# A change to a kernel

A Trainium2 kernel in raw Bass. Each change is traced through the code before it is run; then its result is given, and at the end why.

## The inputs

From the reference program:

~~~python
kernel_name = 'mk_adj_seq_d1_adj_512_87d4fe'
~~~

The reference program's inputs, by name, type and shape:

~~~text
x: float32 [8192, 512]
adj: int32 [8192, 8192]
L0_gnn_W: float32 [512, 64]
L0_gnn_a: float32 [128, 1]
L0_gnn_fc_w: float32 [512, 64]
L0_gnn_fc_b: float32 [512]
L0_gnn_ln1_g: float32 [512]
L0_gnn_ln1_b: float32 [512]
L0_gnn_ln2_g: float32 [512]
L0_gnn_ln2_b: float32 [512]
L0_gnn_fc1_w: float32 [1024, 512]
L0_gnn_fc1_b: float32 [1024]
L0_gnn_fc2_w: float32 [512, 1024]
L0_gnn_fc2_b: float32 [512]
~~~

## The kernel

This version passes the check below. Parts that the changes do not touch are left out, as marked.

~~~python
from contextlib import ExitStack
import numpy as np
import concourse.bass as bass
from concourse import mybir
ALU = mybir.AluOpType
ACT = mybir.ActivationFunctionType
AX_X = mybir.AxisListType.X
F32 = mybir.dt.float32
F32R = mybir.dt.float32r
BF16 = mybir.dt.bfloat16
I32 = mybir.dt.int32
P = 128
N = 8192
D = 512
F = D // 8
FE = F + 2
HID = 2 * D
SLOPE = 0.2
EPS = 1e-5
KT = D // P
HT = HID // P
NT = N // P
BLK = 512
NB = N // BLK
TB = BLK // P
PAIR = 2
NQ = NT // PAIR
RA = 4
RM = 2
RX = 4
SUB = 256
NS = BLK // SUB
TS = SUB // P
GROUP_CHAIN = 2
EPI_CHAIN = 6
MLP_CHAIN = 2
FC1_AT = (0, 0, 1, 2, 4, 6, 7, 9)
GELU_AT = (0, 1, 3, 6, 6, 9, 10, 11)
SPLIT_AT = (2, 4, 4, 7, 10, 11, 12, 13)
FC2_AT = (3, 6, 7, 9, 11, 11, 13, 14)
FC_AT = (5, 8)
X2_AT = (6, 9)
XN_AT = (6, 12)
XT_AT = (9, 12)
HI_AT = (10, 14)
LO_AT = (11, 15)
Y_AT = 15
STORE_AT = 5
LOAD_AT = 6
BIAS_AT = 6
HALF = NQ // NS
WT = NT // 4
WEIGHTS_AT = (0, 1, 3, 5)
STAGE1_AT = 10
BIAS_MM_AT = 13
FC1_PREP_AT = 14
STAGE2_AT = 22
FC2_PREP_AT = 23
ROWS_AT = 29
BIAS3_AT = 31
def gat_layer(nc, x, adj_tiles, w, w_t, a, fc_wt, fc_b, ln1_g, ln1_b, ln2_g, ln2_b,
              fc1_wt, fc1_b, fc2_wt, fc2_b, ident_in, out):
    ctx = ExitStack()
    with ctx:
        def sb(name, shape, dt):
            return ctx.enter_context(nc.sbuf_tensor(name, shape, dt))
        def bank(name):
            return ctx.enter_context(nc.psum_tensor(name, [P, 512], F32))
        def sem(name):
            return ctx.enter_context(nc.semaphore(name))
        def early(names, shape):
            with ExitStack() as own:
                return [own.enter_context(nc.sbuf_tensor(name, shape, F32))[:, :, :] for name in names]
        xin = early([f"xin{i}" for i in range(RX)], [P, TB, D])
        wpos = sb("wpos", [P, NT, 2 * F], F32R)
        wneg = sb("wneg", [P, NT, 2 * F], F32R)
        full = early(["full_pos", "full_neg"], [P, NT, F])
        fc1_hi = sb("fc1_hi", [P, KT, HID], F32R)
        fc1_lo = sb("fc1_lo", [P, KT, HID], F32R)
        fc2_hi = sb("fc2_hi", [P, HT, D], F32R)
        fc2_lo = sb("fc2_lo", [P, HT, D], F32R)
        mpos = sb("mpos", [P, RM, PAIR * BLK], F32R)
        mneg = sb("mneg", [P, RM, PAIR * BLK], F32R)
# ... lines 84 to 93 left out
        mean_wh = sb("mean_wh", [P, 1], F32)
        fc1_bias = sb("fc1_bias", [P, HT], F32)
        stats_2 = sb("stats_2", [P, 2, TB, 6], F32)
        mv_2 = sb("mv_2", [P, 2, TB, 2], F32)
# ... lines 98 to 101 left out
        KIB = 256
        arena = sb("arena", [P, 46 * KIB], F32)
        def part(start, kib):
            return arena[:, start * KIB:(start + kib) * KIB]
        stage = part(28, 16)
        stage1 = stage.rearrange("p (k n) -> p k n", k=KT)
        stage2 = stage.rearrange("p (k n) -> p k n", k=HT)
        ht = part(16, 8).rearrange("p (k n) -> p k n", k=KT)
        w_rows = part(24, 2)[0:F, :]
        wh_all = part(26, 16).rearrange("p (t f) -> p t f", t=NT)
        sact = part(24, 2)[0:NT, 0:3 * P].rearrange("p (c n) -> p c n", c=3)
        adj_ring = part(0, 16).bitcast(I32).rearrange("p (r n) -> p r n", r=RA)
        sign_ring = part(16, 4).bitcast(BF16).rearrange("p (r n) -> p r n", r=RM)
        s_bc = part(20, 4).rearrange("p (r n) -> p r n", r=2)
        a_bc = part(24, 2)
        c_bc = part(26, 2)
        comb = part(28, 2)
        x2 = [part(30 + 4 * i, 4).rearrange("p (t n) -> p t n", t=TS) for i in range(2)]
        xn = part(38, 2)
        tmp = xn
        gl = part(40, 2).rearrange("p (r n) -> p r n", r=2)
        fcb_bc = part(42, 2)
        tail3 = part(40, 1).bitcast(BF16)[0:3, :]
        bias3 = part(44, 1).bitcast(BF16)
        ones3 = part(45, 1).bitcast(BF16)[:, 0:P]
        small = part(42, 4)
        wsb = small[:, 0:KT * FE].rearrange("p (k f) -> p k f", k=KT)
        a2 = sb("a2", [F, 2], F32)
        g1 = sb("g1", [P, KT], F32)
        b1 = sb("b1", [P, KT], F32)
        g2 = sb("g2", [P, KT], F32)
        b2 = sb("b2", [P, KT], F32)
        fc1b = sb("fc1b", [P, HT], F32)
        small = small[:, 5 * NT:].rearrange("p (a n) -> p a n", n=NT)
        sd = small[:, 0:2, :]
        ac = small[:, 2:4, :]
        cols = small[:, 5:9, :]
        bd = small[:, 9:11, :]
        dmax = sb("dmax", [P, 3], F32)
        warm = sb("warm", [P, 2], F32)
        no_nb = sb("no_nb", [P, TB], F32)
        den1 = sb("den1", [P, TB], F32)
        rden = sb("rden", [P, TB], F32)
        sac_dram = nc.dram_tensor("sac_dram", (3, N), F32, kind="Internal").ap()
        banks = [bank(f"bank{i}") for i in range(8)]
        ps_t = banks[0:4]
        ps_wh = banks[4:6]
        ps_wa, ps_misc = banks[6:8]
        ps_dt, ps_dmax, _, ps_s = ps_t
        ps_pos, ps_neg, ps_den, ps_x = banks[0:4]
        ps_f = banks[4:6]
        ps_y = banks[6:8]
        consts_in = sem("consts_in")
        stage1_in = sem("stage1_in")
        stage2_in = sem("stage2_in")
        stage1_read = sem("stage1_read")
        stage2_read = sem("stage2_read")
        hi_copied = sem("hi_copied")
        full_made = sem("full_made")
        rows_in = sem("rows_in")
        carrier = sem("carrier")
        consts_set = sem("consts_set")
        prep_chain = sem("prep_chain")
        bias_mm = sem("bias_mm")
        xin_in = [sem(f"xin_in{i}") for i in range(RX)]
        xin_free = sem("xin_free")
        group_chain = sem("group_chain")
        var1 = sem("var1")
        rstd1 = sem("rstd1")
        xn1 = sem("xn1")
        xt1 = sem("xt1")
        h1 = sem("h1")
        wa_ps = sem("wa_ps")
        wa_sb = sem("wa_sb")
        wh_ps = sem("wh_ps")
        wh_sb = sem("wh_sb")
        dmax_part = sem("dmax_part")
        dmax_row = sem("dmax_row")
# ... lines 180 to 186 left out
        sact_sb = sem("sact_sb")
        sac_out = sem("sac_out")
        mean_ps = sem("mean_ps")
        split_chain = sem("split_chain")
# ... lines 191 to 210 left out
        xb_made = sem("xb_made")
        bias_chain = sem("bias_chain")
        bias3_made = sem("bias3_made")
        den_col = sem("den_col")
# ... lines 215 to 233 left out
        CONSTS = 11
        def has_store(ib, half):
            return not isinstance(ib, int) or 0 <= 2 * ib - 4 + half < 2 * NB - 2
        def blocks(eng, emit):
            emit(0, 0, True, ((False, False), (False, False)))
            emit(1, 1, True, ((False, True), (True, True)))
            with eng.Fori(1, NB // 2) as bi:
                emit(bi * 2, 0, True, ((True, True), (True, True)))
                emit(bi * 2 + 1, 1, True, ((True, True), (True, True)))
            emit(NB, 0, False, ((True, True), (True, True)))
            emit(NB + 1, 1, False, ((True, False), (False, False)))
        @block.sync
        def _(sp):
            xg = x.rearrange("(g t p) n -> g p t n", t=TB, p=P)
            sp.dma_start(xin[0], xg[0]).then_inc(xin_in[0], 16)
            for dst, src in ((ident[:, :], ident_in),
                             (wsb[:, :, 0:F], w.rearrange("(k p) n -> p k n", p=P)), (w_rows, w_t),
                             (a2[:, :], a),
                             (g1[:, :], ln1_g), (b1[:, :], ln1_b), (g2[:, :], ln2_g), (b2[:, :], ln2_b),
                             (fc1b[:, :], fc1_b),
                             (fcw2[0:F, :], fc_wt), (fcw2[F:P, :], fc_wt)):
                sp.dma_start(dst, src).then_inc(consts_in, 16)
# ... lines 256 to 263 left out
            def load_adj(ib, q):
                sp.wait_ge(signed, ib * NQ + (q + 1))
                sp.dma_start(adj_ring[:, q % RA, :],
                             adj_tiles[bass.ds(ib, 1), q].rearrange("b p n -> (b p) n")
                             ).then_inc(adj_in[q % RA], 16)
            for q in range(RA):
                load_adj(0, q)
            sp.wait_ge(sact_sb, 1)
            sp.dma_start(sac_dram[0].rearrange("(t p) -> t p", p=P), sact[:, 0, :]).then_inc(sac_out, 16)
            sp.wait_ge(sac_out, 16)
            sp.dma_start(s_bc[:, 0, :], sac_dram[0:1, 0:BLK].broadcast_to([P, BLK])).then_inc(s_in[0], 16)
            sp.wait_ge(sact_sb, 3)
            for c in range(1, 3):
                sp.dma_start(sac_dram[c].rearrange("(t p) -> t p", p=P), sact[:, c, :]).then_inc(sac_out, 16)
            xs = x.rearrange("(n t p) d -> n p t d", t=TS, p=P)
            os_ = out.rearrange("(n t p) d -> n p t d", t=TS, p=P)
            def block_sp(ib, par, attn, steps):
                first = isinstance(ib, int) and ib == 0
                for q in range(NQ):
                    half, c = divmod(q, HALF)
                    back, front = steps[half]
                    n = 2 * ib - 3 + half
                    if attn and not (first and q < RA):
                        load_adj(ib, q)
                    if first and q == STAGE1_AT:
                        sp.wait_ge(weights_made, NT // WT)
                        sp.wait_ge(mean_ps, 1)
                        sp.dma_start(stage1, fc1_wt.rearrange("(k p) n -> p k n", p=P)).then_inc(stage1_in, 16)
                    if first and q == STAGE2_AT:
                        sp.wait_ge(stage1_read, 1)
                        sp.dma_start(stage2, fc2_wt.rearrange("(k p) n -> p k n", p=P)).then_inc(stage2_in, 16)
                    if first and q == ROWS_AT:
                        sp.wait_ge(stage2_read, 1)
                        sp.dma_start(fcb_bc, fc_b.broadcast_to([P, D])).then_inc(rows_in, 16)
                        sp.dma_start(xn[0:3, :], fc2_b.broadcast_to([3, D])).then_inc(rows_in, 16)
                    if attn and q == 3 * HALF // 4:
                        if first:
                            sp.wait_ge(sac_out, 48)
                        sp.wait_ge(ac_free, ib + 1)
                        for k, dst in ((1, a_bc), (2, c_bc)):
                            sp.dma_start(dst, sac_dram[k:k + 1, bass.ds(ib * BLK, BLK)]
                                         .broadcast_to([P, BLK])).then_inc(ac_in, 16)
                        sp.wait_ge(s_free, ib + 1)
                        nxt = (ib + 1) % NB
                        sp.dma_start(s_bc[:, 1 - par, :], sac_dram[0:1, bass.ds(nxt * BLK, BLK)]
                                     .broadcast_to([P, BLK])).then_inc(s_in[1 - par], 16)
                    odd = half % 2
                    if c == STORE_AT and has_store(ib, half):
                        sp.wait_ge(y_made, n * TS + TS)
                        sp.sem_inc(carrier, 1)
                        sp.dma_start(os_[bass.ds(n - 1, 1)].rearrange("n p t d -> (n p) t d"), x2[odd]
                                     ).then_inc(out_done[odd], 16)
                    if c == LOAD_AT and front:
                        if has_store(ib, half):
                            sp.wait_ge(out_done[odd], (ib - 1) * 16)
                            sp.sem_inc(carrier, 1)
# ... lines 320 to 329 left out
        def _(pool):
            pool.memset(warm[:, :], 0.0).then_inc(consts_set, 1)
            pool.memset(ones[:, :], 1.0).then_inc(consts_set, 1)
            pool.memset(minus_half[:, :], -0.5).then_inc(consts_set, 1)
            pool.wait_ge(consts_set, 4)
            with pool.Fori(0, NB // 2) as gi:
                for par in range(2):
                    pool.wait_ge(var1, gi * 2 + (par + 1))
                    pool.tensor_tensor(rstd_2[:, par, :], var_eps[:, :], minus_half[:, :], ALU.pow
                                       ).then_inc(rstd1, 1)
            pool.wait_ge(wh_sb, 2 * NB + 4)
            pool.wait_ge(exps_set, 2)
            for p in range(NT // WT):
                for c in range(2):
                    tiles = slice(p * WT, (p + 1) * WT)
                    pool.tensor_tensor(full[c][:, tiles, :], wh_all[:, tiles, :],
                                       bd[:, c, tiles].unsqueeze(2).broadcast_to([P, WT, F]), ALU.mult
                                       ).then_inc(full_made, 1)
            pool.wait_ge(prep_chain, 6)
            pool.tensor_tensor(fc1_lo[:, :, :], stage1, fc1_hi[:, :, :].bitcast(F32), ALU.subtract
                               ).then_inc(stage1_read, 1)
            pool.wait_ge(prep_chain, 7)
            pool.tensor_tensor(fc2_lo[:, :, :], stage2, fc2_hi[:, :, :].bitcast(F32), ALU.subtract
                               ).then_inc(stage2_read, 1)
            def block_pool(ib, par, attn, steps):
                for half in range(NS):
                    back, front = steps[half]
                    n = 2 * ib - 3 + half
                    odd = half % 2
                    for c in range(HALF):
                        if front and c == BIAS_AT:
                            if isinstance(ib, int) and ib == 1:
                                pool.wait_ge(rows_in, 32)
                            pool.wait_ge(x_in[odd], ib * 16)
                            for t in range(TS):
                                pool.tensor_tensor(x2[odd][:, t, :], x2[odd][:, t, :], fcb_bc, ALU.add
                                                   ).then_inc(xb_made, 1)
                        for t in range(TS):
                            if front and c == X2_AT[t]:
                                pool.wait_ge(var2, n * TS + (TS + t + 1))
                                pool.tensor_tensor(rstd[:, t:t + 1], var_eps[:, t:t + 1],
                                                   minus_half[:, t:t + 1], ALU.pow).then_inc(rstd2, 1)
                        for h in range(HT):
                            if back and c == SPLIT_AT[h]:
                                pool.wait_ge(mhi_made, n * HT + (h + 1))
                                pool.tensor_tensor(m_lo[:, h % 2, :], gl[:, h % 2, :],
                                                   m_hi[:, h % 2, :].bitcast(F32), ALU.subtract
                                                   ).then_inc(m_made, 1)
            blocks(pool, block_pool)
        @block.scalar
        def _(act):
# ... lines 381 to 387 left out
            def keep(g, par):
                act.wait_ge(wh_ps, g + 1)
                src = ps_wh[par][:, 0:TB * FE].rearrange("p (t c) -> p t c", c=FE)
                act.copy(wh_all[:, bass.ds(g * TB, TB), :], src[:, :, 0:F]).then_inc(wh_sb, 1)
                act.copy(sd[:, :, bass.ds(g * TB, TB)], src[:, :, F:FE].rearrange("p t c -> p c t")
                         ).then_inc(wh_sb, 1)
            def project_act(g, par):
                for k in range(KT):
                    act.wait_ge(xt1, g * KT + (k + 1))
                    act.activation(ht[:, k, :], ps_t[k][:, :], ACT.Identity, bias=b1[:, k:k + 1],
                                   scale=g1[:, k:k + 1]).then_inc(h1, 1)
                    if k == 1 and not (isinstance(g, int) and g == 0):
                        keep(g - 1, 1 - par)
            for g in range(2):
# ... lines 402 to 416 left out
            def high_weights(p):
                tiles = slice(p * WT, (p + 1) * WT)
                for c, wdst in enumerate((wpos, wneg)):
                    act.wait_ge(full_made, 2 * p + c + 1)
                    act.copy(wdst[:, tiles, 0:F], full[c][:, tiles, :]).then_inc(hi_copied, 1)
            def block_act(ib, par, attn, steps):
                act.activation(warm[:, 1:2], warm[:, 0:1], ACT.Gelu)
                for q in range(NQ):
# ... lines 425 to 429 left out
                    if attn:
                        act.wait_ge(signed, ib * NQ + (q + (RA + 1)))
                        act.wait_ge(masks_free, ib * NQ + (q + 1))
                        src = sign_ring[:, q % RM, :]
                        act.activation(mpos[:, q % RM, :], src, ACT.Relu, scale=2.0).then_inc(masks, 1)
                        act.activation(mneg[:, q % RM, :], src, ACT.Relu, scale=-2.0).then_inc(masks, 1)
                    for h in range(HT):
                        if back and c == GELU_AT[h]:
                            act.wait_ge(f_ps, n * HT + (h + 2))
                            act.wait_ge(m_made, n * HT + (h + 1))
                            act.activation(gl[:, h % 2, :], ps_f[h % 2][:, 0:SUB], ACT.Gelu,
                                           bias=fc1_bias[:, h:h + 1]).then_inc(gelu_made, 1)
                    for t in range(TS):
                        if front and c == HI_AT[t]:
                            act.wait_ge(xt2, n * TS + (TS + t + 2))
                            if t == 0:
                                act.wait_ge(f_ps, n * HT + (HT + 1))
                            act.copy(h2_hi[:, :, t * P:(t + 1) * P],
                                     ps_x[:, :].rearrange("p (k n) -> p k n", k=KT)).then_inc(h2hi_made, 1)
            blocks(act, block_act)
        @block.vector
        def _(dve):
# ... lines 452 to 460 left out
            def group_stats(g, turn, par):
                base = g * GROUP_CHAIN
                dve.wait_ge(xin_in[par], turn * 16 + 16)
                for t in range(TB):
                    ins = dve.bn_stats(stats_2[:, par % 2, t, :], xin[par][:, t, :])
                ins.then_inc(group_chain, 1)
                dve.wait_ge(group_chain, base + 1)
                dve.sem_inc(carrier, 1)
                for t in range(TB):
                    ins = dve.bn_aggr(mv_2[:, par % 2, t, :], stats_2[:, par % 2, t, :])
                ins.then_inc(group_chain, 1)
                dve.wait_ge(group_chain, base + 2)
                dve.wait_ge(rstd1, g + 1)
                dve.tensor_scalar(var_eps[:, :], mv_2[:, par % 2, :, 1], EPS, None, ALU.add).then_inc(var1, 1)
            def group_rows(g, par):
                dve.wait_ge(rstd1, g + 2)
                for t in range(TB):
                    ins = dve.tensor_scalar(xin[par][:, t, :], xin[par][:, t, :], mv_2[:, par % 2, t, 0:1],
                                            rstd_2[:, par % 2, t:t + 1], ALU.subtract, ALU.mult)
                ins.then_inc(xn1, 1)
            group_stats(0, 0, 0)
            with dve.Fori(0, NB // RX - 1) as gi:
# ... lines 483 to 491 left out
            dve.tensor_reduce(dmax[:, 0:1], sd[:, 1, :], AX_X, ALU.max).then_inc(dmax_part, 1)
            dve.tensor_scalar(negd[:, :], sd[:, 1, :], -1.0, None, ALU.mult).then_inc(split_chain, 1)
            dve.memset(ps_den[:, :], 0.0).then_inc(split_chain, 1)
            dve.wait_ge(dmax_row, 1)
# ... lines 496 to 498 left out
            dve.wait_ge(dmax_all, 1)
            dve.tensor_scalar(cols[:, 0, :], sd[:, 1, :], dmax[:, 2:3], None, ALU.subtract).then_inc(cols_set, 1)
            dve.tensor_scalar(cols[:, 1, :], sd[:, 0, :], dmax[:, 2:3], 0.0, ALU.add, ALU.min).then_inc(cols_set, 1)
            dve.tensor_scalar(cols[:, 2, :], sd[:, 0, :], dmax[:, 2:3], 0.0, ALU.add, ALU.max).then_inc(cols_set, 1)
            dve.wait_ge(exps_set, 4)
            step = 2
            for i in range(3):
# ... lines 506 to 510 left out
                if i < 2:
                    for c, ddst in enumerate((den_pos, den_neg)):
                        src = bd[:, c, :] if i == 0 else cols[:, c, :]
                        dve.tensor_tensor(cols[:, c, :], src, ddst[:, :, i], ALU.subtract).then_inc(split_chain, 1)
                    step += 2
                    dve.wait_ge(split_chain, step)
            def low_weights(p):
                tiles = slice(p * WT, (p + 1) * WT)
                for c, wdst in enumerate((wpos, wneg)):
                    dve.wait_ge(hi_copied, 2 * p + c + 1)
                    dve.tensor_tensor(wdst[:, tiles, F:2 * F], full[c][:, tiles, :],
                                      wdst[:, tiles, 0:F].bitcast(F32), ALU.subtract).then_inc(low_made, 1)
                dve.wait_ge(low_made, 2 * p + 2)
                dve.sem_inc(weights_made, 1)
                if p == NT // WT - 1:
                    dve.wait_ge(mean_ps, 1)
                    dve.tensor_scalar(mean_wh[0:F, :], ps_wh[0][0:F, 0:1], 1.0 / N, None, ALU.mult
                                      ).then_inc(split_chain, 1)
                    dve.wait_ge(split_chain, step + 1)
            def prepare(q):
                if q == FC1_PREP_AT:
                    dve.wait_ge(bias_mm, 1)
                    dve.tensor_tensor(fc1_bias[:, :], ps_y[0][:, 0:HT], fc1b[:, :], ALU.add).then_inc(prep_chain, 1)
                    for k in range(KT):
                        dve.tensor_scalar(stage1[:, k, :], stage1[:, k, :], g2[:, k:k + 1], None, ALU.mult
                                          ).then_inc(prep_chain, 1)
                if q == FC1_PREP_AT + 2:
                    dve.wait_ge(prep_chain, 5)
                    dve.tensor_copy(fc1_hi[:, :, :], stage1).then_inc(prep_chain, 1)
                if q == FC2_PREP_AT:
                    dve.wait_ge(stage2_in, 16)
                    dve.tensor_copy(fc2_hi[:, :, :], stage2).then_inc(prep_chain, 1)
                if q == BIAS3_AT:
                    dve.wait_ge(rows_in, 32)
                    dve.memset(ones3, 1.0).then_inc(bias_chain, 1)
                    for p3 in range(3):
                        dve.tensor_copy(tail3, xn[0:3, :]).then_inc(bias_chain, 1)
                        dve.wait_ge(bias_chain, 1 + 3 * p3 + 1)
                        if p3 == 0:
                            dve.tensor_scalar(bias3[0:3, :], tail3, ident[0:3, 0:1], None, ALU.mult
                                              ).then_inc(bias_chain, 1)
                        else:
                            dve.scalar_tensor_tensor(out=bias3[0:3, :], in0=tail3, scalar=ident[0:3, p3:p3 + 1],
                                                     in1=bias3[0:3, :], op0=ALU.mult, op1=ALU.add
                                                     ).then_inc(bias_chain, 1)
                        dve.tensor_tensor(xn[0:3, :], xn[0:3, :], tail3, ALU.subtract).then_inc(bias_chain, 1)
                        dve.wait_ge(bias_chain, 1 + 3 * p3 + 3)
                    dve.sem_inc(bias3_made, 1)
            def s_loads(ib, par):
                if isinstance(ib, int):
                    return (ib // 2 + 1) * 16
                return (ib - par) * 8 + 16
            def sign(ib, par, q):
                dve.wait_ge(masks, ib * (2 * NQ) + (2 * q + 2))
                for u in range(PAIR):
                    j = PAIR * q + u
                    ins = dve.tensor_scalar(sign_ring[:, q % RM, u * BLK:(u + 1) * BLK], s_bc[:, par, :],
                                            negd[:, j:j + 1], 0.5, ALU.is_ge, ALU.subtract)
                ins.then_inc(sign_made, 1)
                if q == NQ - 1:
                    dve.wait_ge(sign_made, ib * NQ + NQ)
                    dve.sem_inc(s_free, 1)
            def mask_sign(ib, q):
                k = ib * NQ + q
                dve.wait_ge(sign_made, k + 1)
                dve.wait_ge(adj_in[q % RA], ib * (16 * NQ // RA) + 16 * (q // RA + 1))
                dve.scalar_tensor_tensor(out=sign_ring[:, q % RM, :], in0=adj_ring[:, q % RA, :], scalar=0.0,
                                         in1=sign_ring[:, q % RM, :], op0=ALU.is_gt, op1=ALU.mult
                                         ).then_inc(signed, 1)
            def epilogue(ib, q):
                e = ib * EPI_CHAIN
                if q == 0:
                    dve.wait_ge(attn_ps, ib + 1)
                    dve.wait_ge(ac_in, ib * 32 + 32)
                    dve.wait_ge(comb_free, ib + 1)
                    dve.tensor_tensor(comb, a_bc, ps_pos[:, :], ALU.mult).then_inc(epi_chain, 1)
                    dve.tensor_tensor(tmp, c_bc, ps_neg[:, :], ALU.mult).then_inc(epi_chain, 1)
                    dve.wait_ge(epi_chain, e + 1)
                    h = P // 2
                    dve.tensor_tensor(a_bc[0:h, :], a_bc[0:h, :], ps_den[0:h, :], ALU.mult).then_inc(den_parts, 1)
                    dve.tensor_tensor(a_bc[h:P, :], c_bc[h:P, :], ps_den[h:P, :], ALU.mult).then_inc(den_parts, 1)
                if q == 1:
                    dve.wait_ge(den_parts, ib * 2 + 2)
                    dve.sem_inc(attn_ps_free, 1)
                    dve.wait_ge(epi_chain, e + 2)
                    dve.tensor_tensor(comb, comb, tmp, ALU.add).then_inc(epi_chain, 1)
                if q == 3:
                    dve.wait_ge(den_col, ib + 1)
                    dve.tensor_scalar(no_nb[:, :], ps_x[:, 0:TB], 0.0, None, ALU.is_equal).then_inc(epi_chain, 1)
                    dve.wait_ge(epi_chain, e + 4)
                    dve.tensor_tensor(den1[:, :], no_nb[:, :], ps_x[:, 0:TB], ALU.add).then_inc(epi_chain, 1)
                    dve.wait_ge(epi_chain, e + 5)
                    dve.sem_inc(den_col_read, 1)
                    dve.reciprocal(rden[:, :], den1[:, :]).then_inc(epi_chain, 1)
                if q == 5:
                    dve.wait_ge(den_sum, ib + 1)
                    dve.tensor_scalar(c_bc, ps_x[:, :], 0.0, None, ALU.is_equal).then_inc(den_read, 1)
                    dve.wait_ge(den_read, ib + 1)
                    dve.wait_ge(epi_chain, e + 6)
                    dve.scalar_tensor_tensor(out=comb, in0=c_bc, scalar=mean_wh[:, 0:1], in1=comb,
                                             op0=ALU.mult, op1=ALU.add).then_inc(comb_made, 1)
                    dve.wait_ge(comb_made, ib + 1)
                    dve.sem_inc(ac_free, 1)
            def rows_and_stats(n, half, t):
# ... lines 615 to 618 left out
                dve.scalar_tensor_tensor(out=slot, in0=ps_x[:, :], scalar=rden[:, tile:tile + 1], in1=slot,
                                         op0=ALU.mult, op1=ALU.add).then_inc(x2_made, 1)
                dve.wait_ge(x2_made, n * TS + (t + 1))
                dve.bn_stats(stats[:, t, :], slot).then_inc(mlp_chain, 1)
# ... lines 623 to 625 left out
                dve.wait_ge(mlp_chain, c + 2)
                dve.tensor_scalar(var_eps[:, t:t + 1], mv[:, t, 1:2], EPS, None, ALU.add).then_inc(var2, 1)
            def normalise(n, half, t):
                dve.wait_ge(rstd2, n * TS + (t + 1))
                dve.wait_ge(xt2, n * TS + (t + 1))
                dve.tensor_scalar(xn, x2[half][:, t, :], mv[:, t, 0:1], rstd[:, t:t + 1],
                                  ALU.subtract, ALU.mult).then_inc(xn2, 1)
            def low_half(n, t):
                dve.wait_ge(h2hi_made, n * TS + (t + 1))
                cut = slice(t * P, (t + 1) * P)
                dve.tensor_tensor(h2_lo[:, :, cut], ps_x[:, :].rearrange("p (k n) -> p k n", k=KT),
                                  h2_hi[:, :, cut].bitcast(F32), ALU.subtract).then_inc(h2_made, 1)
            def gelu_high(n, h):
                dve.wait_ge(gelu_made, n * HT + (h + 3))
                dve.wait_ge(m_free, n * HT + (h + 1))
                dve.tensor_copy(m_hi[:, h % 2, :], gl[:, h % 2, :]).then_inc(mhi_made, 1)
            def finish_rows(n, half):
                dve.wait_ge(y_ps, n + 1)
                for t in range(TS):
                    slot = x2[1 - half][:, t, :]
                    dve.tensor_tensor(slot, ps_y[t][:, :], slot, ALU.add).then_inc(y_made, 1)
            def block_dve(ib, par, attn, steps):
                if attn:
                    dve.wait_ge(s_in[par], s_loads(ib, par))
# ... lines 650 to 678 left out
        def _(pe):
# ... lines 680 to 685 left out
            def transpose_group(g, par, k):
                if k == 0:
                    pe.wait_ge(xn1, g + 1)
                for t in range(TB):
                    ins = pe.transpose(ps_t[k][:, t * P:(t + 1) * P], xin[par][:, t, k * P:(k + 1) * P],
                                       ident[:, :])
                ins.then_inc(xt1, 1)
                if k == KT - 1:
                    pe.wait_ge(xt1, g * KT + KT)
                    pe.sem_inc(xin_free, 1)
            def project(g, par):
                pe.wait_ge(wh_sb, g * 2 + 2)
                for k in range(KT):
                    pe.wait_ge(h1, g * KT + (k + 1))
                    for t in range(TB):
                        ins = pe.matmul(ps_wh[par % 2][:, t * FE:(t + 1) * FE], ht[:, k, t * P:(t + 1) * P],
                                        wsb[:, k, :], start=(k == 0 and t == 0),
                                        stop=(k == KT - 1 and t == TB - 1))
                    if k == KT - 1:
                        ins.then_inc(wh_ps, 1)
                    if not (isinstance(g, int) and g == NB - 1):
                        transpose_group(g + 1, (par + 1) % RX, k)
            for k in range(KT):
                ins = pe.matmul(ps_wa[:, 2 * k:2 * k + 2], w_rows[:, k * P:(k + 1) * P], a2[:, :],
                                start=True, stop=True)
            ins.then_inc(wa_ps, 1)
            for k in range(KT):
                transpose_group(0, 0, k)
# ... lines 714 to 726 left out
            for t in range(NT):
                ins = pe.matmul(ps_wh[0][0:F, 0:1], wh_all[:, t, :], ones[:, 0:1], start=(t == 0), stop=(t == NT - 1))
            ins.then_inc(mean_ps, 1)
            pe.wait_ge(exps_set, 4)
            for c in range(2):
                ins = pe.transpose(ps_misc[0:NT, c * P:(c + 1) * P], ac[:, c, :], ident[:, :])
            ins.then_inc(ac_ps, 1)
            def attention(ib, q):
                pe.wait_ge(masks, ib * (2 * NQ) + (2 * q + 6))
                if isinstance(ib, int) and ib == 0 and q % (WT // PAIR) == 0:
                    pe.wait_ge(weights_made, q // (WT // PAIR) + 1)
# ... lines 738 to 745 left out
                for c, (m, dw) in enumerate(((mpos, den_pos), (mneg, den_neg))):
                    for u in range(PAIR):
# ... lines 748 to 750 left out
                        ins = pe.matmul(ps_den[o:o + 3, :], dw[:, j, :], half, start=(q == 0), stop=(q == NQ - 1),
                                        tile_position=(0, o))
                ins.then_inc(masks_free, 1)
                if q == NQ - 1:
                    pe.wait_ge(masks_free, ib * NQ + (NQ + RM))
                    pe.sem_inc(attn_ps, 1)
            def denominators(ib, q):
                if q == 1:
                    pe.wait_ge(den_parts, ib * 2 + 2)
                    for t in range(TB):
                        ins = pe.matmul(ps_x[:, t:t + 1], a_bc[:, t * P:(t + 1) * P], ones[:, 0:1],
                                        start=True, stop=True)
                    ins.then_inc(den_col, 1)
                if q == 3:
                    pe.wait_ge(den_col_read, ib + 1)
                    pe.matmul(ps_x[:, :], ones[:, :], a_bc, start=True, stop=True).then_inc(den_sum, 1)
            def fc(ib, n, half, t):
                pe.wait_ge(comb_made, ib + 1)
                if t > 0:
                    pe.wait_ge(x2_made, n * TS + t)
                c = (half * TS + t) * P
                pe.matmul(ps_x[:, :], comb[:, c:c + P], fcw2[:, :], start=True, stop=True).then_inc(fc_ps, 1)
                if half == NS - 1 and t == TS - 1:
                    pe.wait_ge(fc_ps, n * TS + TS)
                    pe.sem_inc(comb_free, 1)
            def transpose_rows(n, t):
                pe.wait_ge(xn2, n * TS + (t + 1))
                if t == 0:
                    pe.wait_ge(x2_made, n * TS + TS)
                pe.wait_ge(h2_made, n * TS + (t + 1))
                for k in range(KT):
                    ins = pe.transpose(ps_x[:, k * P:(k + 1) * P], xn[:, k * P:(k + 1) * P], ident[:, :])
                ins.then_inc(xt2, 1)
            def fc1(n, h):
                if h == 0:
                    pe.wait_ge(h2_made, n * TS + (TS + 1))
                pe.wait_ge(gelu_made, n * HT + (h + 1))
                cut = slice(h * P, (h + 1) * P)
                i = 0
                for wt, v in ((fc1_hi, h2_hi), (fc1_lo, h2_hi), (fc1_hi, h2_lo)):
                    for k in range(KT):
                        ins = pe.matmul(ps_f[h % 2][:, 0:SUB], wt[:, k, cut], v[:, k, :],
                                        start=(i == 0), stop=(i == 3 * KT - 1))
                        i += 1
                ins.then_inc(f_ps, 1)
            def fc2(ib, n, h):
                if h == 0:
                    pe.wait_ge(y_made, n * TS + TS)
                    if isinstance(ib, int) and ib == 1:
                        pe.wait_ge(bias3_made, 1)
                    for t in range(TS):
                        pe.matmul(ps_y[t][:, :], ones3[0:3, :], bias3[0:3, :], start=True, stop=False)
                pe.wait_ge(m_made, n * HT + (h + 3))
                for t in range(TS):
                    cut = slice(t * P, (t + 1) * P)
                    for i, (m, wt) in enumerate(((m_hi, fc2_hi), (m_hi, fc2_lo), (m_lo, fc2_hi))):
                        ins = pe.matmul(ps_y[t][:, :], m[:, h % 2, cut], wt[:, h, :],
                                        start=False, stop=(h == HT - 1 and i == 2))
                ins.then_inc(m_free, 1)
                if h == HT - 1:
                    pe.wait_ge(m_free, n * HT + (HT + 2))
                    pe.sem_inc(y_ps, 1)
            def block_pe(ib, par, attn, steps):
                for q in range(NQ):
                    half, c = divmod(q, HALF)
                    back, front = steps[half]
                    n = 2 * ib - 3 + half
                    for h in range(HT):
                        if back and c == FC2_AT[h]:
                            fc2(ib, n, h)
                        if back and c == FC1_AT[h]:
                            fc1(n, h)
                    if isinstance(ib, int) and ib == 0 and q == BIAS_MM_AT:
                        pe.wait_ge(stage1_in, 16)
                        for h in range(HT):
                            for k in range(KT):
                                ins = pe.matmul(ps_y[0][:, h:h + 1], stage1[:, k, h * P:(h + 1) * P],
                                                b2[:, k:k + 1], start=(k == 0), stop=(k == KT - 1))
                        ins.then_inc(bias_mm, 1)
                    if steps[0][1]:
                        denominators(ib - 1, q)
                    for t in range(TS):
                        if front and c == XT_AT[t]:
                            transpose_rows(n + 1, t)
                        if front and c == FC_AT[t]:
                            fc(ib - 1, n + 1, half, t)
                    if attn:
                        attention(ib, q)
            blocks(pe, block_pe)
def kernel(**inputs):
    import concourse.bacc as bacc
    from concourse.bass_utils import run_bass_kernel_spmd
    nc = bacc.Bacc("TRN2", target_bir_lowering=False, num_devices=1)
    g = {k.replace("L0_gnn_", ""): np.asarray(v) for k, v in inputs.items()}
    adj = g["adj"].reshape(NB, BLK, NQ, PAIR, P).transpose(0, 2, 4, 3, 1).reshape(NB, NQ, P, PAIR * BLK)
    def columns(v):
        return v.reshape(-1, P).T
    arrays = {
        "x": g["x"], "adj_tiles": adj, "w": g["W"], "w_t": g["W"].T, "a": g["a"].reshape(2, F).T,
        "fc_wt": g["fc_w"].T, "fc_b": g["fc_b"].reshape(1, D),
        "ln1_g": columns(g["ln1_g"]), "ln1_b": columns(g["ln1_b"]),
        "ln2_g": columns(g["ln2_g"]), "ln2_b": columns(g["ln2_b"]),
        "fc1_wt": g["fc1_w"].T, "fc1_b": columns(g["fc1_b"]),
        "fc2_wt": g["fc2_w"].T, "fc2_b": g["fc2_b"].reshape(1, D),
        "ident_in": np.eye(P, dtype=np.float32),
    }
    arrays = {k: np.ascontiguousarray(v) for k, v in arrays.items()}
    aps = {k: nc.dram_tensor("in_" + k, v.shape, mybir.dt.from_np(v.dtype), kind="ExternalInput").ap()
           for k, v in arrays.items()}
    out = nc.dram_tensor("out", (N, D), F32, kind="ExternalOutput").ap()
# ... lines 861 to 864 left out
~~~

## The check

Each version is built for the chip and then run in the instruction-level simulator with its race detector on. The run must end, and the outputs must be finite and agree with the reference within bounds. A version can fail by a data race, a semaphore race, a deadlock, NaN or inf, wrong values, a read of memory that it has not written, or a refusal by the build. The simulator fills memory that was never written with NaN and refuses most reads of bytes that still belong to an earlier tile.

## Change 1, to the kernel above

~~~diff
--- before.py
+++ after.py
@@ -52,12 +52,13 @@
 WT = NT // 4
 WEIGHTS_AT = (0, 1, 3, 5)
 STAGE1_AT = 10
-BIAS_MM_AT = 13
-FC1_PREP_AT = 14
-STAGE2_AT = 22
-FC2_PREP_AT = 23
-ROWS_AT = 29
-BIAS3_AT = 31
+FC1_PREP_AT = 10
+BIAS_MM_AT = 10
+ROW3_AT = 14
+BIAS3_AT = 16
+STAGE2_AT = 21
+FC2_PREP_AT = 22
+FCB_AT = 30
 def gat_layer(nc, x, adj_tiles, w, w_t, a, fc_wt, fc_b, ln1_g, ln1_b, ln2_g, ln2_b,
               fc1_wt, fc1_b, fc2_wt, fc2_b, ident_in, out):
     ctx = ExitStack()
@@ -121,7 +122,8 @@
         tmp = xn
         gl = part(40, 2).rearrange("p (r n) -> p r n", r=2)
         fcb_bc = part(42, 2)
-        tail3 = part(40, 1).bitcast(BF16)[0:3, :]
+        row3 = c_bc[0:3, :]
+        tail3 = part(24, 1).bitcast(BF16)[0:3, :]
         bias3 = part(44, 1).bitcast(BF16)
         ones3 = part(45, 1).bitcast(BF16)[:, 0:P]
         small = part(42, 4)
@@ -158,7 +160,8 @@
         stage2_read = sem("stage2_read")
         hi_copied = sem("hi_copied")
         full_made = sem("full_made")
-        rows_in = sem("rows_in")
+        row3_in = sem("row3_in")
+        fcb_in = sem("fcb_in")
         carrier = sem("carrier")
         consts_set = sem("consts_set")
         prep_chain = sem("prep_chain")
@@ -291,14 +294,17 @@
                         sp.dma_start(stage1, fc1_wt.rearrange("(k p) n -> p k n", p=P)).then_inc(stage1_in, 16)
                     if first and q == STAGE2_AT:
                         sp.wait_ge(stage1_read, 1)
+                        sp.wait_ge(bias_mm, 1)
                         sp.dma_start(stage2, fc2_wt.rearrange("(k p) n -> p k n", p=P)).then_inc(stage2_in, 16)
-                    if first and q == ROWS_AT:
-                        sp.wait_ge(stage2_read, 1)
-                        sp.dma_start(fcb_bc, fc_b.broadcast_to([P, D])).then_inc(rows_in, 16)
-                        sp.dma_start(xn[0:3, :], fc2_b.broadcast_to([3, D])).then_inc(rows_in, 16)
+                    if first and q == ROW3_AT:
+                        sp.wait_ge(sac_out, 48)
+                        sp.dma_start(row3, fc2_b.broadcast_to([3, D])).then_inc(row3_in, 16)
+                    if first and q == FCB_AT:
+                        sp.wait_ge(stage2_read, 2)
+                        sp.dma_start(fcb_bc, fc_b.broadcast_to([P, D])).then_inc(fcb_in, 16)
                     if attn and q == 3 * HALF // 4:
                         if first:
-                            sp.wait_ge(sac_out, 48)
+                            sp.wait_ge(bias3_made, 1)
                         sp.wait_ge(ac_free, ib + 1)
                         for k, dst in ((1, a_bc), (2, c_bc)):
                             sp.dma_start(dst, sac_dram[k:k + 1, bass.ds(ib * BLK, BLK)]
@@ -345,12 +351,9 @@
                     pool.tensor_tensor(full[c][:, tiles, :], wh_all[:, tiles, :],
                                        bd[:, c, tiles].unsqueeze(2).broadcast_to([P, WT, F]), ALU.mult
                                        ).then_inc(full_made, 1)
-            pool.wait_ge(prep_chain, 6)
-            pool.tensor_tensor(fc1_lo[:, :, :], stage1, fc1_hi[:, :, :].bitcast(F32), ALU.subtract
-                               ).then_inc(stage1_read, 1)
-            pool.wait_ge(prep_chain, 7)
-            pool.tensor_tensor(fc2_lo[:, :, :], stage2, fc2_hi[:, :, :].bitcast(F32), ALU.subtract
-                               ).then_inc(stage2_read, 1)
+            pool.wait_ge(prep_chain, KT + 1)
+            pool.tensor_tensor(fc2_lo[:, 0:HT // 2, :], stage2[:, 0:HT // 2, :],
+                               fc2_hi[:, 0:HT // 2, :].bitcast(F32), ALU.subtract).then_inc(stage2_read, 1)
             def block_pool(ib, par, attn, steps):
                 for half in range(NS):
                     back, front = steps[half]
@@ -359,7 +362,7 @@
                     for c in range(HALF):
                         if front and c == BIAS_AT:
                             if isinstance(ib, int) and ib == 1:
-                                pool.wait_ge(rows_in, 32)
+                                pool.wait_ge(fcb_in, 16)
                             pool.wait_ge(x_in[odd], ib * 16)
                             for t in range(TS):
                                 pool.tensor_tensor(x2[odd][:, t, :], x2[odd][:, t, :], fcb_bc, ALU.add
@@ -529,22 +532,33 @@
                     dve.wait_ge(split_chain, step + 1)
             def prepare(q):
                 if q == FC1_PREP_AT:
-                    dve.wait_ge(bias_mm, 1)
-                    dve.tensor_tensor(fc1_bias[:, :], ps_y[0][:, 0:HT], fc1b[:, :], ALU.add).then_inc(prep_chain, 1)
+                    dve.wait_ge(stage1_in, 16)
                     for k in range(KT):
-                        dve.tensor_scalar(stage1[:, k, :], stage1[:, k, :], g2[:, k:k + 1], None, ALU.mult
+                        dve.tensor_scalar(fc1_hi[:, k, :], stage1[:, k, :], g2[:, k:k + 1], None, ALU.mult
                                           ).then_inc(prep_chain, 1)
                 if q == FC1_PREP_AT + 2:
-                    dve.wait_ge(prep_chain, 5)
-                    dve.tensor_copy(fc1_hi[:, :, :], stage1).then_inc(prep_chain, 1)
+                    dve.wait_ge(prep_chain, KT)
+                    for k in range(KT):
+                        ins = dve.scalar_tensor_tensor(out=fc1_lo[:, k, :], in0=stage1[:, k, :],
+                                                       scalar=g2[:, k:k + 1], in1=fc1_hi[:, k, :].bitcast(F32),
+                                                       op0=ALU.mult, op1=ALU.subtract)
+                    ins.then_inc(stage1_read, 1)
                 if q == FC2_PREP_AT:
+                    dve.wait_ge(bias_mm, 1)
+                    dve.tensor_tensor(fc1_bias[:, :], ps_y[0][:, 0:HT], fc1b[:, :], ALU.add).then_inc(bias_chain, 1)
                     dve.wait_ge(stage2_in, 16)
-                    dve.tensor_copy(fc2_hi[:, :, :], stage2).then_inc(prep_chain, 1)
+                    for i in range(2):
+                        part_h = slice(i * HT // 2, (i + 1) * HT // 2)
+                        dve.tensor_copy(fc2_hi[:, part_h, :], stage2[:, part_h, :]).then_inc(prep_chain, 1)
+                if q == FC2_PREP_AT + 2:
+                    dve.wait_ge(prep_chain, KT + 2)
+                    dve.tensor_tensor(fc2_lo[:, HT // 2:, :], stage2[:, HT // 2:, :],
+                                      fc2_hi[:, HT // 2:, :].bitcast(F32), ALU.subtract).then_inc(stage2_read, 1)
                 if q == BIAS3_AT:
-                    dve.wait_ge(rows_in, 32)
+                    dve.wait_ge(row3_in, 16)
                     dve.memset(ones3, 1.0).then_inc(bias_chain, 1)
                     for p3 in range(3):
-                        dve.tensor_copy(tail3, xn[0:3, :]).then_inc(bias_chain, 1)
+                        dve.tensor_copy(tail3, row3).then_inc(bias_chain, 1)
                         dve.wait_ge(bias_chain, 1 + 3 * p3 + 1)
                         if p3 == 0:
                             dve.tensor_scalar(bias3[0:3, :], tail3, ident[0:3, 0:1], None, ALU.mult
@@ -553,7 +567,7 @@
                             dve.scalar_tensor_tensor(out=bias3[0:3, :], in0=tail3, scalar=ident[0:3, p3:p3 + 1],
                                                      in1=bias3[0:3, :], op0=ALU.mult, op1=ALU.add
                                                      ).then_inc(bias_chain, 1)
-                        dve.tensor_tensor(xn[0:3, :], xn[0:3, :], tail3, ALU.subtract).then_inc(bias_chain, 1)
+                        dve.tensor_tensor(row3, row3, tail3, ALU.subtract).then_inc(bias_chain, 1)
                         dve.wait_ge(bias_chain, 1 + 3 * p3 + 3)
                     dve.sem_inc(bias3_made, 1)
             def s_loads(ib, par):
@@ -820,13 +834,14 @@
                             fc2(ib, n, h)
                         if back and c == FC1_AT[h]:
                             fc1(n, h)
-                    if isinstance(ib, int) and ib == 0 and q == BIAS_MM_AT:
+                    if isinstance(ib, int) and ib == 0 and BIAS_MM_AT <= q < BIAS_MM_AT + HT:
+                        h = q - BIAS_MM_AT
                         pe.wait_ge(stage1_in, 16)
-                        for h in range(HT):
-                            for k in range(KT):
-                                ins = pe.matmul(ps_y[0][:, h:h + 1], stage1[:, k, h * P:(h + 1) * P],
-                                                b2[:, k:k + 1], start=(k == 0), stop=(k == KT - 1))
-                        ins.then_inc(bias_mm, 1)
+                        for k in range(KT):
+                            ins = pe.matmul(ps_y[0][:, h:h + 1], stage1[:, k, h * P:(h + 1) * P],
+                                            b2[:, k:k + 1], start=(k == 0), stop=(k == KT - 1))
+                        if h == HT - 1:
+                            ins.then_inc(bias_mm, 1)
                     if steps[0][1]:
                         denominators(ib - 1, q)
                     for t in range(TS):
~~~

### Trace

1. Diff, hunk by hunk.
 - Constants: FC1_PREP_AT 14→10, BIAS_MM_AT 13→10, new ROW3_AT 14, BIAS3_AT 31→16, STAGE2_AT 22→21, FC2_PREP_AT 23→22, ROWS_AT gone, new FCB_AT 30.
 - Views: `row3 = c_bc[0:3, :]`, `tail3` moves from `part(40, 1)` to `part(24, 1)`.
 - Semaphores: `rows_in` replaced by `row3_in` and `fcb_in`.
 - Sync: stage2 also waits `bias_mm`; the row load is split into `row3` and `fcb_bc`; the wait before the first `a_bc`/`c_bc` load becomes `bias3_made`.
 - Pool: `fc1_lo` removed, half of `fc2_lo` kept; the block-1 wait becomes `fcb_in` 16.
 - Vector: `prepare` writes `fc1_hi` and `fc1_lo` straight from `stage1`, and `fc2_hi` in halves; `fc1_bias` moves to q 22; the bias3 split works on `row3`.
 - Tensor: the bias matmuls are spread, one `h` per trip.

2. Loop sizes. NT = 8192/128 = 64, NQ = 64/2 = 32, NS = 512/256 = 2, so HALF = 32/2 = 16. Then `3 * HALF // 4` is 12. FC1_PREP at 10 and 12, FC2_PREP at 22 and 24, bias matmuls at q 10..17.

3. Arena addresses in KiB. `sact` and `a_bc` 24–26, `wh_all` 26–42, `c_bc` 26–28, `stage` 28–44, `fcb_bc` 42–44, `bias3` 44–45, `ones3` from 45. `small` is 42–46, 1024 floats; after 320 floats its rows are 64 floats each. So `bias3` (floats 512–768) lies over `ac[1]` and `cols` 0 and 1, and `ones3` (768–832) over `cols` 2.
 Can the earlier bias3 overwrite live `ac` or `cols`? The bias code runs after `row3_in`, whose DMA follows `sac_out` 48. That count includes the two stores issued after `sact_sb` 3, thus after the transposes of `ac`. The vector engine passed `exps_set` 4 before its den work on `cols`, and its own waits on `split_chain` cover that work, so those bytes are dead by then.

4. `row3` and `tail3`. `row3` covers bytes of `wh_all` tiles 0–7. The sync stream passes `wait_ge(weights_made, NT // WT)` and `wait_ge(mean_ps, 1)` at q 10, before q 14, so the readers of `wh_all` are done. `tail3` covers `sact` bytes on partitions 0–2; `sac_out` 48 means the three stores have finished reading. No stale reader remains on either view.

5. fc1 preparation. At q 10 the vector stream waits `stage1_in` 16 and makes four `fc1_hi` slices, raising `prep_chain` to 4. At q 12 it waits KT = 4 and computes `stage1*g2 - fc1_hi` into `fc1_lo`, raising `stage1_read` to 1 on the last of four. `stage1` is no longer written, so the tensor engine's reads beside these meet only reads, and `b2` is now multiplied by the unscaled `stage1`, as the old matmul at q 13 did before the scaling.
 Stage1 arrival: the sync stream at q 10 first does `load_adj(0, 10)`, waiting `signed` 11. The scalar wait `q + (RA + 1)` shows `signed` carries an offset of 4, so masks 0..6 suffice. How far the vector stream is ahead at q 10 lies in omitted lines of block_dve; the printed counts show no cycle here.

6. fc2 preparation. Two copies raise `prep_chain` to 5 and 6; pool waits 5 and does the first half, the vector engine waits 6 = KT+2 and does the second. `stage2_read` reaches 2, which `fcb_bc` at q 30 waits for, before it overwrites the end of `stage`. Both engines read SBUF only. The counts agree.

7. bias matmuls. h = 0 at q 10, h = 7 at q 17; only h = 7 increments `bias_mm`. Each column's four matmuls are consecutive in the queue, so a later `start` clearing the bank's bits, as the Trainium skill's PSUM page states, meets only finished columns. The vector read of `ps_y[0]` waits `bias_mm` 1.

8. The sync stream around the moved wait. The question is whether `bias3_made` can come before the wait on it. In block_sp with ib = 0, trips in program order give:
 - q 10: waits for `weights_made` and `mean_ps`, stage1 DMA.
 - q 11: `load_adj` only.
 - q 12: `load_adj(0, 12)`, then `if attn and q == 3 * HALF // 4:` is true, since `emit(0, 0, True, ...)` gives attn. `if first: sp.wait_ge(bias3_made, 1)`.
 - q 14: `wait_ge(sac_out, 48)` and the `row3` DMA with `row3_in` += 16.
 The only printed increment of `bias3_made` is `dve.sem_inc(bias3_made, 1)`, at the end of `prepare(16)`. That branch opens with `dve.wait_ge(row3_in, 16)`. The only increment of `row3_in` is the sync DMA at q 14, two trips past the wait at q 12 on the same instruction stream.

9. Possible exits from that cycle. `bias3_made` starts at zero unless an omitted line raises it; the diff shows no new increment, and the old code waited for it only in `fc2` at ib = 1. The q 12 branch is a Python test, so it is emitted at exactly that trip, and the engine's sequencer does not step past an unmet wait. The sync stream therefore halts with `bias3_made` at 0. Adjacency loads from q 13 on are not issued either, so `mask_sign` for q 13 waits on `adj_in[1]` for ever and the other engines drain to a stop. This does not depend on timing.

10. Anything earlier. Work reached before the halt is the fc1 preparation, the first bias matmuls and the first dozen attention trips. Steps 3 to 7 found no unordered access there. New operands are legal: `scalar_tensor_tensor` takes SBUF inputs starting at partition 0, and `g2` has 128 partitions, read as [P, 1]. No allocation grew.

11. Weighing. The wait on `bias3_made` at q 12 precedes, in one stream, the DMA at q 14 on which that increment depends: a cycle on every schedule. No race precedes it on the printed lines. The forecast is that the run never ends and is reported as a deadlock.

Verdict before the run: it deadlocks (chance of passing: 2 in 100).

### Result

The version deadlocked.

~~~text
DeadlockException: Deadlock detected!
simulate(): machine quiescent with 44 timeline(s) still parked — deadlock:
  core 0 I-1494: parked on SemWait { wait: SyncWait { sync_type: semaphore, id: 153, ant_name: Some("signed"), wait_mode: sem_ge_imm, wait_value: Some(18), wait_reg: None }, receive_overhead_ns: 4 }
  core 0 I-149: parked on SemWait { wait: SyncWait { sync_type: semaphore, id: 168, ant_name: Some("bias3_made"), wait_mode: sem_ge_imm, wait_value: Some(1), wait_reg: None }, receive_overhead_ns: 0 }
  core 0 I-2830: parked on SemWait { wait: SyncWait { sync_type: semaphore, id: 144, ant_name: Some("adj_in1"), wait_mode: sem_ge_imm, wait_value: Some(64), wait_reg: None }, receive_overhead_ns: 7 }
  core 0 I-5257: parked on SemWait { wait: SyncWait { sync_type: semaphore, id: 154, ant_name: Some("masks"), wait_mode: sem_ge_imm, wait_value: Some(32), wait_reg: None }, receive_overhead_ns: 29 }
[cut]
~~~

## Trying a fix

Step 8 found this fault. I-149 is the sync stream's wait for `bias3_made` 1 at trip 12; the `row3` DMA stands at trip 14. The parked `adj_in1` 64 is slot 1's fourth load, q 13. The wait must follow both that DMA and the loads that `prepare(16)` needs.

~~~diff
--- before.py
+++ after.py
@@ -303,5 +303,5 @@
                         sp.wait_ge(stage2_read, 2)
                         sp.dma_start(fcb_bc, fc_b.broadcast_to([P, D])).then_inc(fcb_in, 16)
-                    if attn and q == 3 * HALF // 4:
+                    if attn and q == (3 * NQ // 4 if first else 3 * HALF // 4):
                         if first:
                             sp.wait_ge(bias3_made, 1)
~~~

The first block's wait moves to trip 24, behind `row3` and adjacency loads 0 to 24, so `prepare(16)` can finish and `a_bc` and `c_bc` stay protected. `ac_in` still gains 32 before the block-1 epilogue. The `s_bc` load for block 1 moves too; a left-out early use could matter, but eight trips likely leave room. The other risk is a race between the new preparation and later users of the arena, hidden by the deadlock. Chance of passing: 85 in 100.

The patched version passed the check.

The pass confirms that trip 24 is late enough for `bias3_made` and early enough for what block 1 reads, in the simulator; it was not run on a chip. The patch cures the fault and keeps the whole change. It gives up an early issue: the first `a_bc` and `c_bc` loads and the `s_bc` load for block 1 are issued twelve trips later. The `s_bc` load did not need the new wait. That eight trips "likely leave room" was a guess at left-out lines.

## Why change 1 failed

The rule comes from the code: a stream that stops at an unmet wait cannot issue what comes after it. Before the change this place waited for `sac_out` 48, whose DMAs the same stream issues before the loop. A chip would hang too; the Trainium skill's hang page lists unsatisfiable semaphore waits as a cause (not run).

The trace in hindsight. The forecast was right. Step 8 decided it, and step 9 rightly named q 13 and `adj_in[1]`.

Step 10 is loose in its count, "the first dozen attention trips": the loads up to q 12 serve trips 0 to 12, which are thirteen.

Step 5 left open how far the vector stream runs ahead, since those lines of `block_dve` are omitted. The result does not show how far that is, but it shows no cycle at q 10, because the sync stream had reached q 12. The patched version, with only the first block's trip number moved, bears out steps 3 to 7 in the simulator.

To carry over. When a wait is switched to a new semaphore, list the instructions that lead to its increment and check that any on the same stream are issued before the wait, with the trip numbers worked out (here 12 against 14).
